# A change to a kernel

A Trainium2 kernel in Tile for eight cores. Each change is traced through the code before it is run; then its result is given, and at the end why.

## The reference

~~~python
import numpy as np
import jax
import jax.numpy as jnp
def _softmax(x, axis=-1):
    return jax.nn.softmax(x, axis=axis)
def _gelu(x):
    return jax.nn.gelu(x, approximate=True)
def _silu(x):
    return jax.nn.silu(x)
def _sigmoid(x):
    return jax.nn.sigmoid(x)
def _layernorm(x, axis=-1, eps=1e-05):
    m = jnp.mean(x, axis=axis, keepdims=True)
    v = jnp.var(x, axis=axis, keepdims=True)
    return (x - m) / jnp.sqrt(v + eps)
def _scatter_add(tgt, idx, src, axis=0):
    return tgt.at[idx].add(src)
def _segment_sum(src, seg, n):
    return jax.ops.segment_sum(src, seg, n)
kernel_name = 'mk_cond_resid_d2_seqx_r8_08b205'
def setup_float32(seed: int=0):
    np.random.seed(seed)
    _w = jnp.asarray
    def _rec_inputs():
        import jax
        import jax.numpy as jnp
        _rk = jax.random.key(0)
        x = -0.0003929 + 0.9999 * jax.random.normal(jax.random.fold_in(_rk, 1), (128, 32, 256), jnp.float32)
        _lenS = 32 - jax.random.randint(jax.random.fold_in(_rk, 7), (128,), 0, max(1, 32 // 4) + 1, jnp.int32)
        _lenS2 = 32 - jax.random.randint(jax.random.fold_in(_rk, 8), (128,), 0, max(1, 32 // 4) + 1, jnp.int32)
        cond_2048 = 0.00782532 + 1.00527 * jax.random.normal(jax.random.fold_in(_rk, 11), (128, 256), jnp.float32)
        return (x, cond_2048)
    x, cond_2048 = _rec_inputs()
    def _L0_cond_setup():
        import jax, jax.numpy as jnp
        import numpy as np
        HEADS = 16
        EPS = 1e-06
        def _rms_norm(x, g):
            xf = x.astype(jnp.float32)
            y = xf * jax.lax.rsqrt(jnp.mean(xf * xf, axis=-1, keepdims=True) + EPS)
            return y.astype(x.dtype) * g
        key = jax.random.key(0)
        ks = jax.random.split(key, 6)
        b, n, dim, emb_dim = (4, 256, 256, 256)
        d_head = dim // HEADS
        return {'x': jax.random.normal(ks[0], (b, n, dim), jnp.float32), 'emb': jax.random.normal(ks[1], (b, 1, emb_dim), jnp.float32), 'W_emb': jax.random.normal(ks[2], (emb_dim, 2 * dim), jnp.float32) * emb_dim ** (-0.5), 'b_emb': jnp.zeros((2 * dim,), jnp.float32), 'g_norm': jnp.ones((dim,), jnp.float32), 'W_qkv': jax.random.normal(ks[3], (dim, 3 * dim), jnp.float32) * dim ** (-0.5), 'g_q': jnp.ones((d_head,), jnp.float32), 'g_k': jnp.ones((d_head,), jnp.float32), 'W_out': jax.random.normal(ks[4], (dim, dim), jnp.float32) * dim ** (-0.5)}
    _L0_cond_all = _L0_cond_setup()
    _L0_cond_in = {k: v for k, v in _L0_cond_all.items() if k in ('W_emb', 'b_emb', 'g_norm', 'W_qkv', 'g_q', 'g_k', 'W_out')}
    del _L0_cond_all
    def _L1_cond_setup():
        import jax, jax.numpy as jnp
        import numpy as np
        B, T, D = (16, 128, 256)
        key = jax.random.key(0)
        k0, k1, k2, k3 = jax.random.split(key, 4)
        scale = 1.0 / np.sqrt(D)
        return {'initial_state': jax.random.normal(k0, (B, D), jnp.float32), 'inputs': jax.random.normal(k1, (B, T, D), jnp.float32), 'W_ih': jax.random.normal(k2, (D, 3 * D), jnp.float32) * scale, 'W_hh': jax.random.normal(k3, (D, 3 * D), jnp.float32) * scale, 'b_ih': jnp.zeros((3 * D,), jnp.float32), 'b_hh': jnp.zeros((3 * D,), jnp.float32)}
    _L1_cond_all = _L1_cond_setup()
    _L1_cond_in = {k: v for k, v in _L1_cond_all.items() if k in ('W_ih', 'W_hh', 'b_ih', 'b_hh')}
    del _L1_cond_all
    return {'x': x, 'cond_2048': cond_2048, 'L0_cond_W_emb': _L0_cond_in['W_emb'], 'L0_cond_b_emb': _L0_cond_in['b_emb'], 'L0_cond_g_norm': _L0_cond_in['g_norm'], 'L0_cond_W_qkv': _L0_cond_in['W_qkv'], 'L0_cond_g_q': _L0_cond_in['g_q'], 'L0_cond_g_k': _L0_cond_in['g_k'], 'L0_cond_W_out': _L0_cond_in['W_out'], 'L1_cond_W_ih': _L1_cond_in['W_ih'], 'L1_cond_W_hh': _L1_cond_in['W_hh'], 'L1_cond_b_ih': _L1_cond_in['b_ih'], 'L1_cond_b_hh': _L1_cond_in['b_hh']}
def reference_float32(x, cond_2048, L0_cond_W_emb, L0_cond_b_emb, L0_cond_g_norm, L0_cond_W_qkv, L0_cond_g_q, L0_cond_g_k, L0_cond_W_out, L1_cond_W_ih, L1_cond_W_hh, L1_cond_b_ih, L1_cond_b_hh):
    import jax
    import jax.numpy as jnp
    def _L0_cond_ref(x, emb, W_emb, b_emb, g_norm, W_qkv, g_q, g_k, W_out):
        import jax, jax.numpy as jnp
        import numpy as np
        HEADS = 16
        EPS = 1e-06
        def _rms_norm(x, g):
            xf = x.astype(jnp.float32)
            y = xf * jax.lax.rsqrt(jnp.mean(xf * xf, axis=-1, keepdims=True) + EPS)
            return y.astype(x.dtype) * g
        b, n, dim = x.shape
        h = HEADS
        d = dim // h
        scale_shift = emb @ W_emb + b_emb
        scale, shift = jnp.split(scale_shift, 2, axis=-1)
        xn = _rms_norm(x, g_norm) * (1.0 + scale) + shift
        qkv = xn @ W_qkv
        qkv = qkv.reshape(b, n, 3, h, d)
        q, k, v = jnp.moveaxis(qkv, 2, 0)
        q = jnp.swapaxes(q, 1, 2)
        k = jnp.swapaxes(k, 1, 2)
        v = jnp.swapaxes(v, 1, 2)
        q = _rms_norm(q, g_q)
        k = _rms_norm(k, g_k)
        logits = jnp.einsum('bhqd,bhkd->bhqk', q, k) * d ** (-0.5)
        attn = jax.nn.softmax(logits, axis=-1)
        o = jnp.einsum('bhqk,bhkd->bhqd', attn, v)
        o = jnp.swapaxes(o, 1, 2).reshape(b, n, dim)
        return o + o @ W_out
    def _L1_cond_ref(initial_state, inputs, W_ih, W_hh, b_ih, b_hh):
        import jax, jax.numpy as jnp
        import numpy as np
        B, T, D = (16, 128, 256)
        def cell(h, x):
            gi = x @ W_ih + b_ih
            gh = h @ W_hh + b_hh
            i_r, i_z, i_n = jnp.split(gi, 3, axis=-1)
            h_r, h_z, h_n = jnp.split(gh, 3, axis=-1)
            r = jax.nn.sigmoid(i_r + h_r)
            z = jax.nn.sigmoid(i_z + h_z)
            n = jnp.tanh(i_n + r * h_n)
            h_new = (1.0 - z) * n + z * h
            return (h_new, h_new)
        xs = jnp.swapaxes(inputs, 0, 1)
        _, hs = jax.lax.scan(cell, initial_state, xs)
        return jnp.swapaxes(hs, 0, 1)
    x = x + _L0_cond_ref(x, cond_2048[:, None, :], L0_cond_W_emb, L0_cond_b_emb, L0_cond_g_norm, L0_cond_W_qkv, L0_cond_g_q, L0_cond_g_k, L0_cond_W_out)
    x = x + _L1_cond_ref(cond_2048, x, L1_cond_W_ih, L1_cond_W_hh, L1_cond_b_ih, L1_cond_b_hh)
    return x
_drawn_inputs = setup_float32
def setup_float32(seed=0):
    import zlib
    import numpy as np
    out = dict(_drawn_inputs(seed))
    spreads = {'L0_cond_b_emb': (0.0, 0.1),
     'L0_cond_g_norm': (1.0, 0.2),
     'L0_cond_g_q': (1.0, 0.2),
     'L0_cond_g_k': (1.0, 0.2),
     'L1_cond_b_ih': (0.0, 0.318),
     'L1_cond_b_hh': (0.0, 0.46)}
    factors = {}
    for name, (base, spread) in spreads.items():
        noise = np.random.default_rng([zlib.crc32(name.encode()), seed]).standard_normal(out[name].shape)
        drawn = base * np.exp(spread * noise) if base else spread * noise
        out[name] = jnp.asarray(drawn.astype(out[name].dtype))
    for name, factor in factors.items():
        out[name] = (out[name] * factor).astype(out[name].dtype)
    return out
def setup_inputs():
    return {k: jnp.asarray(v).astype(jnp.bfloat16) for k, v in setup_float32(0).items()}
def reference(**inputs):
    out = reference_float32(**{k: v.astype(jnp.float32) for k, v in inputs.items()})
    return jax.tree.map(lambda v: v.astype(jnp.bfloat16), out)
~~~

## The kernel

This version passes the check below.

~~~python
import concourse.bass as bass
import concourse.tile as tile
from concourse import mybir
from concourse.masks import make_identity
BF = mybir.dt.bfloat16
F32 = mybir.dt.float32
AF = mybir.ActivationFunctionType
OP = mybir.AluOpType
ET = mybir.EngineType
AX = mybir.AxisListType
def input_shard_spec():
    sh = ("core_a", "core_b", "hbm")
    return {"x": (sh, None, None), "cond_2048": (sh, None)}
def kernel(tc, ins, outs):
    nc = tc.nc
    out = outs[0]
    V_, A_, P_, T_ = nc.vector, nc.scalar, nc.gpsimd, nc.tensor
    def row(ap, n):
        return ap.rearrange("(o n) -> o n", o=1)
    def mm(o, l, r, start, stop=True):
        return T_.matmul(o, lhsT=l, rhs=r, start=start, stop=stop, skip_group_check=True)
    with tc.sbuf_pool(name="sb", bufs=1) as sb, tc.psum_pool(name="ps", bufs=1) as psp, \
            tc.manual_schedule(engines={ET.PE, ET.Activation, ET.DVE, ET.Pool}):
        PS = psp.tile([128, 8, 512], F32, name="PS")
        x_sb = sb.tile([128, 4, 256], BF, name="x_sb")
        cond = sb.tile([16, 256], BF, name="cond")
        wemb = sb.tile([128, 2, 512], BF, name="wemb")
        wqkv = sb.tile([128, 2, 768], BF, name="wqkv")
        wout = sb.tile([128, 2, 256], BF, name="wout")
        wih = sb.tile([128, 2, 768], BF, name="wih")
        whh = sb.tile([128, 2, 768], BF, name="whh")
        bemb = sb.tile([1, 512], BF, name="bemb")
        gn = sb.tile([1, 256], BF, name="gn")
        gqk = sb.tile([1, 2, 16], BF, name="gqk")
        bias2 = sb.tile([2, 768], BF, name="bias2")
        xin = ins["x"][:, :, :].rearrange("(g j) t c -> g t j c", j=4)
        kp = lambda n: ins[n][:, :].rearrange("(k p) n -> p k n", p=128)
        A_.preload_act_table_set("natural_log_exp_and_others")
        for g in range(4):
            nc.sync.dma_start(out=x_sb[32 * g:32 * g + 32], in_=xin[g])
        nc.scalar.dma_start(out=cond[:], in_=ins["cond_2048"][:, :])
        nc.scalar.dma_start(out=wemb[:], in_=kp("L0_cond_W_emb"))
        nc.sync.dma_start(out=wqkv[:], in_=kp("L0_cond_W_qkv"))
        ident = sb.tile([128, 128], BF, name="ident")
        make_identity(nc, ident[:])
        P_.dma_start(out=bemb[:], in_=row(ins["L0_cond_b_emb"][:], 512))
        P_.dma_start(out=gn[:], in_=row(ins["L0_cond_g_norm"][:], 256))
        mask8 = sb.tile([128, 8], BF, name="mask8")
        P_.memset(mask8[:], 1.0)
        P_.affine_select(out=mask8[:], in_=mask8[:], pattern=[[-16, 8]], compare_op=OP.is_ge, fill=0.0, base=0, channel_multiplier=1)
        P_.affine_select(out=mask8[:], in_=mask8[:], pattern=[[16, 8]], compare_op=OP.is_ge, fill=0.0, base=15, channel_multiplier=-1)
        P_.dma_start(out=gqk[:, 0], in_=row(ins["L0_cond_g_q"][:], 16))
        P_.dma_start(out=gqk[:, 1], in_=row(ins["L0_cond_g_k"][:], 16))
        nc.sync.dma_start(out=wout[:], in_=kp("L0_cond_W_out"))
        nc.sync.dma_start(out=wih[:], in_=kp("L1_cond_W_ih"))
        nc.sync.dma_start(out=whh[:], in_=kp("L1_cond_W_hh"))
        P_.dma_start(out=bias2[0:1, :], in_=row(ins["L1_cond_b_ih"][:], 768))
        P_.dma_start(out=bias2[1:2, :], in_=row(ins["L1_cond_b_hh"][:], 768))
        ones = sb.tile([128, 512], BF, name="ones")
        V_.memset(ones[:], 1.0)
        eps = sb.tile([128, 1], F32, name="eps")
        V_.memset(eps[:], 1e-6)
        selc = sb.tile([2, 3], BF, name="selc")
        V_.memset(selc[:], 0.5)
        V_.memset(selc[:, 0:1], 1.0)
        V_.memset(selc[0:1, 1:2], 1.0)
        V_.memset(selc[0:1, 2:3], 0.0)
        bl = sb.tile([128, 4, 32], BF, name="bl")
        V_.memset(bl[:], 0.0)
        trz = sb.tile([128, 32, 2], F32, name="trz")
        P_.memset(trz[:], 0.0)
        def warm(n, cols=128):
            for _ in range(n):
                mm(PS[:, 7, 512 - cols:512], ones[:, 0:128], ones[:, 0:cols], False)
        mm(PS[:, 7, :], ones[:, 0:128], ones[:], True)
        warm(7, 512)
        identh = sb.tile([128, 128], BF, name="identh")
        ident2 = sb.tile([128, 128], BF, name="ident2")
        ident4 = sb.tile([128, 128], BF, name="ident4")
        E32 = sb.tile([32, 4, 128], BF, name="E32")
        mask2 = sb.tile([128, 2, 32], BF, name="mask2")
        mc = sb.tile([128, 2], F32, name="mc")
        idm = sb.tile([128, 2, 128], BF, name="idm")
        wom = sb.tile([128, 2, 2, 256], BF, name="wom")
        wa = sb.tile([128, 2, 768], BF, name="wa")
        G = sb.tile([128, 2, 16], BF, name="G")
        SH = sb.tile([128, 2, 16], BF, name="SH")
        condT = sb.tile([128, 2, 16], BF, name="condT")
        kcol = sb.tile([128, 1], F32, name="kcol")
        cols = sb.tile([128, 4], F32, name="cols")
        gqx = sb.tile([1, 2, 8, 16], BF, name="gqx")
        S = sb.tile([128, 2, 33, 16], BF, name="S")
        Bm = [sb.tile([128, 2, 16], BF, name=f"Bm{i}") for i in range(2)]
        Am = [sb.tile([128, 2, 16], BF, name=f"Am{i}") for i in range(2)]
        tz = [sb.tile([128, 32], F32, name=f"tz{i}") for i in range(2)]
        xm = [sb.tile([128, 2, 256], BF, name=f"xm{i}") for i in range(2)]
        oneh = sb.tile([16, 4, 4, 32], BF, name="oneh")
        SHV = sb.tile([16, 256], BF, name="SHV")
        vt = [sb.tile([128, 2, 256], BF, name=f"vt{i}") for i in range(2)]
        kbd = [sb.tile([128, 16, 2, 32], BF, name=f"kbd{i}") for i in range(2)]
        qn = [sb.tile([128, 2, 256], BF, name=f"qn{i}") for i in range(2)]
        kqs = [sb.tile([128, 4, 256], BF, name=f"kqs{i}") for i in range(2)]
        sq = [sb.tile([128, 4, 256], BF, name=f"sq{i}") for i in range(2)]
        kh = [sb.tile([128, 512], BF, name=f"kh{i}") for i in range(2)]
        lnr = [sb.tile([32, 256], F32, name=f"lnr{i}") for i in range(2)]
        rT = [sb.tile([32, 256], BF, name=f"rT{i}") for i in range(2)]
        ssq = sb.tile([128, 4], F32, name="ssq")
        rr = sb.tile([128, 4], F32, name="rr")
        junk = [sb.tile([128, 256], BF, name=f"junk{i}") for i in range(4)]
        dg = [sb.tile([128, 128], BF, name=f"dg{i}") for i in range(4)]
        pes = [sb.tile([128, 16, 32], BF, name=f"pe{i}") for i in range(4)]
        pts = [sb.tile([128, 16, 32], BF, name=f"pt{i}") for i in range(4)]
        oTs = [sb.tile([128, 2, 2, 4, 32], BF, name=f"oT{i}") for i in range(4)]
        sms = [sb.tile([128, 16], F32, name=f"sm{i}") for i in range(4)]
        rss = [sb.tile([128, 16], F32, name=f"rs{i}") for i in range(4)]
        nms = [sb.tile([128, 4, 4], BF, name=f"nm{i}") for i in range(4)]
        x2T = sb.tile([128, 2, 32, 4, 4], BF, name="x2T")
        bcol = sb.tile([128, 6, 3], F32, name="bcol")
        gir = [sb.tile([128, 8, 2, 16], BF, name=f"gir{i}") for i in range(2)]
        giz = [sb.tile([128, 8, 2, 16], BF, name=f"giz{i}") for i in range(2)]
        gin = [sb.tile([128, 8, 2, 16, 2], BF, name=f"gin{i}") for i in range(2)]
        every = sb.tile([128, 4, 8, 256], BF, name="every")
        stage = sb.tile([128, 4, 256], BF, name="stage")
        for j in range(4):
            if j % 2 == 0:
                A_.activation(junk[j][:], x_sb[:, j], AF.Square, accum_out=ssq[:, j:j + 1])
            else:
                V_.scalar_tensor_tensor(junk[j][:], x_sb[:, j], 1.0, x_sb[:, j], OP.mult, OP.mult, accum_out=ssq[:, j:j + 1])
        A_.activation(rr[:], ssq[:], AF.Ln, scale=1.0 / 256, bias=eps[:])
        A_.activation(rr[:], rr[:], AF.Exp, scale=-0.5)
        pm = PS[:, 3]
        for k in range(2):
            mm(pm[:, k * 16:k * 16 + 16], cond[:, k * 128:k * 128 + 128], ident[0:16, 0:16], k == 0)
        V_.tensor_copy(condT[:], pm[:, 0:32].rearrange("p (k b) -> p k b", k=2))
        for m in range(2):
            mm(pm[:, 128 + m:129 + m], gn[:, m * 128:m * 128 + 128], ones[0:1, 0:1], False)
        for m in range(4):
            o = pm[:, 64 + m * 16:80 + m * 16]
            mm(o, bemb[:, m * 128:m * 128 + 128], ones[0:1, 0:16], False)
            for k in range(2):
                mm(o, wemb[:, k, m * 128:m * 128 + 128], condT[:, k], False)
        V_.tensor_copy(oneh[:], ident[0:16, 0:16].rearrange("b (g j) -> b j g", j=4).unsqueeze(3).to_broadcast([16, 4, 4, 32]))
        for i in range(4):
            V_.tensor_copy(bl[:, i, 8 * i:8 * i + 8], mask8[:])
        for j in range(4):
            V_.tensor_scalar_mul(dg[j][:], ident[:], rr[:, j:j + 1])
            h, j2 = j // 2, j % 2
            for k in range(2):
                mm(PS[:, 4 * h, k * 256 + j2 * 128:k * 256 + j2 * 128 + 128], x_sb[:, j, k * 128:k * 128 + 128], dg[j][:], j2 == 0 and k == 0)
        V_.tensor_copy(SH[:], pm[:, 96:128].rearrange("p (m b) -> p m b", m=2))
        V_.tensor_copy(cols[:, 0:2], pm[:, 128:130])
        V_.scalar_tensor_tensor(G[:], pm[:, 64:96].rearrange("p (m b) -> p m b", m=2), 1.0, cols[:, 0:2].unsqueeze(2).to_broadcast([128, 2, 16]), OP.add, OP.mult)
        def bc(a, h):
            return a.rearrange("p (g j) -> p j g", j=4)[:, 2 * h:2 * h + 2].unsqueeze(3).to_broadcast([128, 2, 4, 32])
        tok = lambda a: a.rearrange("p (j g t) -> p j g t", j=2, g=4)
        def kq_c0(i):
            return (256 if i < 2 else 0) + (i % 2) * 128
        def pkq(h, i):
            return PS[:, 4 * h + 1 + i // 2, (i % 2) * 256:(i % 2) * 256 + 256]
        def shift_mm(h, w):
            for i in (2 * w, 2 * w + 1):
                for k in range(2):
                    mm(tok(pkq(h, i)), wqkv[:, k, kq_c0(i):kq_c0(i) + 128], bc(SH[:, k], h), i % 2 == 0 and k == 0)
        def modulate(h):
            for k in range(2):
                V_.tensor_tensor(tok(xm[h][:, k]), tok(PS[:, 4 * h, k * 256:k * 256 + 256]), bc(G[:, k], h), OP.mult)
        def kq_mm(h, w):
            for i in (2 * w, 2 * w + 1):
                for k in range(2):
                    mm(pkq(h, i), wqkv[:, k, kq_c0(i):kq_c0(i) + 128], xm[h][:, k], False)
        def kq_ev(h, w):
            kq = kqs[h][:, 2 * w:2 * w + 2]
            A_.copy(kq, PS[:, 4 * h + 1 + w].rearrange("p (i n) -> p i n", i=2))
            (V_ if h == 0 else P_).tensor_tensor(sq[h][:, 2 * w:2 * w + 2], kq, kq, OP.mult)
        def ss_mm(h, w):
            for i in (2 * w, 2 * w + 1):
                mm(PS[0:32, 4 * h + 3, 0:256], bl[:, i], sq[h][:, i], i == 0)
        def rsq(h):
            A_.activation(lnr[h][:], PS[0:32, 4 * h + 3, 0:256], AF.Ln, scale=1.0 / 16, bias=eps[0:32])
            A_.activation(rT[h][:], lnr[h][:], AF.Exp, scale=-0.5)
        def rb_mm(h):
            for i in range(4):
                mm(pkq(h, i), E32[:, i], rT[h][:], i % 2 == 0)
        def normed(h):
            V_.scalar_tensor_tensor(kh[h][:], kqs[h][:, 0:2].rearrange("p i n -> p (i n)"), kcol[:], PS[:, 4 * h + 1], OP.mult, OP.mult)
            V_.tensor_tensor(kbd[h][:], kh[h][:].rearrange("p (b k) -> p b k", k=32).unsqueeze(2).to_broadcast([128, 16, 2, 32]), mask2[:].unsqueeze(1).to_broadcast([128, 16, 2, 32]), OP.mult)
            V_.tensor_tensor(qn[h][:].rearrange("p i n -> p (i n)"), kqs[h][:, 2:4].rearrange("p i n -> p (i n)"), PS[:, 4 * h + 2], OP.mult)
        def v_mm(h):
            pv = PS[:, 4 * h]
            for j2 in range(2):
                o = pv[:, j2 * 256:j2 * 256 + 256]
                for k in range(2):
                    mm(o, xm[h][:, k, j2 * 128:j2 * 128 + 128], wqkv[:, k, 512:768], j2 == 0 and k == 0)
                mm(o, oneh[:, 2 * h + j2].rearrange("b g t -> b (g t)"), SHV[:], False)
        def v_ev(h):
            A_.copy(vt[h][:], PS[:, 4 * h].rearrange("p (j c) -> p j c", j=2))
        def regs(j):
            h, j2 = j // 2, j % 2
            b0, cb = 4 * h, 128 * j2
            return h, j2, b0, cb, PS[:, b0:b0 + 4, cb:cb + 128]
        def att_a(j):
            h, j2, b0, cb, Lb = regs(j)
            pe, nm = pes[j], nms[j]
            for half in range(2):
                for g in range(4):
                    for r in range(4):
                        rows = slice(32 * r, 32 * r + 32)
                        mm(PS[32 * g:32 * g + 32, b0 + r, cb + half * 64:cb + half * 64 + 64], qn[h][rows, half, j2 * 128 + g * 32:j2 * 128 + g * 32 + 32],
                           kbd[h][rows, half * 8 + j2 * 4 + g].rearrange("p s k -> p (s k)"), half == 0)
            for u in range(2):
                v = Lb[:, 2 * u:2 * u + 2].rearrange("p r (h k) -> p r h k", k=32)
                V_.tensor_reduce(nm[:, 2 * u:2 * u + 2], v, op=OP.max, axis=AX.X, negate=True)
            for u in range(2):
                for r in (2 * u, 2 * u + 1):
                    mm(Lb[:, r].rearrange("p (h k) -> p h k", k=32), ident[:], nm[:, r].unsqueeze(2).to_broadcast([128, 4, 32]), False)
                hs = slice(8 * u, 8 * u + 8)
                A_.activation(pe[:, hs].rearrange("p (r h) k -> p r (h k)", r=2), Lb[:, 2 * u:2 * u + 2], AF.Exp)
        def att_b(j):
            h, j2, b0, cb, Lb = regs(j)
            pe, pt, sm, rs = pes[j], pts[j], sms[j], rss[j]
            for u in range(2):
                hs = slice(8 * u, 8 * u + 8)
                V_.tensor_reduce(sm[:, hs], pe[:, hs], op=OP.add, axis=AX.X)
                V_.reciprocal(rs[:, hs], sm[:, hs])
                P_.tensor_tensor(pe[:, hs], pe[:, hs], rs[:, hs].unsqueeze(2).to_broadcast([128, 8, 32]), OP.mult)
        def att_c(j):
            h, j2, b0, cb, Lb = regs(j)
            pe, pt, oT = pes[j], pts[j], oTs[j]
            for u in range(2):
                hs = slice(8 * u, 8 * u + 8)
                V_.transpose(pt[:, hs].rearrange("p h k -> p (h k)"), pe[:, hs].rearrange("p h k -> p (h k)"))
            ptv = pt[:].rearrange("p (r f s) x -> p r f (s x)", r=4, f=2)
            for half in range(2):
                for r in range(4):
                    h0 = half * 128 + r * 32
                    for g in range(4):
                        rows = slice(32 * g, 32 * g + 32)
                        mm(PS[32 * r:32 * r + 32, b0 + g, cb + half * 64:cb + half * 64 + 64], vt[h][rows, j2, h0:h0 + 32], ptv[rows, r, half], half == 0)
            oTv = oT[:].rearrange("p f s g x -> p g (f s) x")
            for u in range(2):
                A_.copy(oTv[:, 2 * u:2 * u + 2], PS[:, b0 + 2 * u:b0 + 2 * u + 2, cb:cb + 128].rearrange("p g (h x) -> p g h x", x=32))
            X = PS[:, b0 + 3 - j2, 256:512].rearrange("p (m n) -> p m n", m=2)
            for m in range(2):
                mm(X[:, m], x_sb[:, j, m * 128:m * 128 + 128], ident[:], m == 0)
            for m in range(2):
                for s in range(2):
                    mm(X[:, m], idm[:, s], oT[:, m, s].rearrange("p g x -> p (g x)"), False)
                for half in range(2):
                    for s in range(2):
                        mm(X[:, m], wom[:, s, half, m * 128:m * 128 + 128], oT[:, half, s].rearrange("p g x -> p (g x)"), False)
            A_.copy(x2T[:, :, :, :, j].rearrange("p m t g -> p m g t"), X.rearrange("p m (g t) -> p m g t", g=4))
        shift_mm(0, 0)
        modulate(0)
        kq_mm(0, 0)
        shift_mm(0, 1)
        kq_mm(0, 1)
        modulate(1)
        V_.tensor_copy(gqx[:], gqk[:].unsqueeze(2).to_broadcast([1, 2, 8, 16]))
        kq_ev(0, 0)
        shift_mm(1, 0)
        kq_mm(1, 0)
        ss_mm(0, 0)
        kq_ev(0, 1)
        shift_mm(1, 1)
        kq_mm(1, 1)
        ss_mm(0, 1)
        kq_ev(1, 0)
        rsq(0)
        for s in range(2):
            mm(PS[:, 3, 256 + s:257 + s], gqx[:, s].rearrange("o h d -> o (h d)"), ones[0:1, 0:1], s == 0)
        V_.tensor_copy(cols[:, 2:4], PS[:, 3, 256:258])
        V_.scalar_tensor_tensor(kcol[:], cols[:, 2:3], 0.25, cols[:, 3:4], OP.mult, OP.mult)
        for k in range(2):
            mm(PS[0:16, 7, 256:512], SH[:, k], wqkv[:, k, 512:768], k == 0)
        V_.tensor_copy(SHV[:], PS[0:16, 7, 256:512])
        V_.tensor_copy(E32[:].rearrange("p i (h d) -> p (i h) d", d=16), ident[0:32, 0:32].unsqueeze(2).to_broadcast([32, 32, 16]))
        V_.tensor_reduce(mc[:], mask8[:].rearrange("p (a s) -> p s a", s=2), op=OP.add, axis=AX.X)
        V_.tensor_copy(mask2[:], mc[:].unsqueeze(2).to_broadcast([128, 2, 32]))
        rb_mm(0)
        kq_ev(1, 1)
        v_mm(0)
        ss_mm(1, 0)
        ss_mm(1, 1)
        normed(0)
        v_ev(0)
        rsq(1)
        rb_mm(1)
        att_a(0)
        normed(1)
        att_a(1)
        v_mm(1)
        v_ev(1)
        for s in range(2):
            V_.tensor_scalar_mul(idm[:, s], ident[:], mc[:, s:s + 1])
            V_.tensor_scalar_mul(wom[:, s], wout[:], mc[:, s:s + 1])
        att_b(0)
        att_a(2)
        att_c(0)
        att_b(1)
        att_a(3)
        att_c(1)
        att_b(2)
        att_b(3)
        att_c(2)
        att_c(3)
        A_.preload_act_table_set("exp_and_others")
        V_.tensor_scalar_mul(wa[:], whh[:], 0.5)
        V_.tensor_scalar_mul(S[:, :, 0], condT[:], -2.0)
        V_.tensor_scalar_mul(Bm[0][:], condT[:], 2.0)
        V_.tensor_scalar_mul(identh[:], ident[:], -0.5)
        V_.tensor_scalar_mul(ident2[:], ident[:], 2.0)
        V_.tensor_scalar_mul(ident4[:], ident[:], 4.0)
        R = PS[:, 0, 0:32]
        Z = PS[:, 1, 0:32]
        N = PS[:, 2, 0:64]
        so = PS[:, 2, 64:128]
        nn = PS[:, 2, 128:160]
        for m in range(6):
            mm(PS[:, 4, 3 * m:3 * m + 3], bias2[:, m * 128:m * 128 + 128], selc[:], m == 0)
        V_.tensor_copy(bcol[:], PS[:, 4, 0:18].rearrange("p (m s) -> p m s", s=3))
        for i in range(2):
            for c in range(2):
                V_.tensor_copy(gin[i][:, :, c, :, 0], bcol[:, 4 + c, 2:3].unsqueeze(2).to_broadcast([128, 8, 16]))
        gsl = lambda gate: PS[:, (3, 5, 6)[gate], 0:256].rearrange("p (c t b) -> p c t b", c=2, t=8)
        def gi_mm(g, gate):
            for c in range(2):
                m = slice(gate * 256 + c * 128, gate * 256 + c * 128 + 128)
                for k in range(2):
                    mm(gsl(gate)[:, c], wih[:, k, m], x2T[:, k, g * 8:(g + 1) * 8].rearrange("p t g j -> p t (g j)"), c == 0 and k == 0)
        def gi_ev(g, gate):
            o = (gir, giz, gin)[gate][g % 2]
            o = (o[:, :, :, :, 1] if gate == 2 else o[:]).rearrange("p t c b -> p c t b")
            s = 1 if gate == 2 else 0
            if gate == 0:
                for c in range(2):
                    A_.activation(o[:, c], gsl(gate)[:, c], AF.Identity, bias=bcol[:, gate * 2 + c, s:s + 1])
            else:
                V_.tensor_tensor(o, gsl(gate), bcol[:, gate * 2:gate * 2 + 2, s:s + 1].unsqueeze(3).to_broadcast([128, 2, 8, 16]), OP.add)
        def inject(t, gate):
            p, tl = (t // 8) % 2, t % 8
            mm((R, Z, N)[gate], (ident2, ident2, ident4)[gate][:], (gir, giz, gin)[gate][p][:, tl], True)
        def hmm(t, gate, W, v):
            for c in range(2):
                m = slice(gate * 256 + c * 128, gate * 256 + c * 128 + 128)
                for k in range(2):
                    if gate < 2:
                        mm((R, Z)[gate][:, c * 16:c * 16 + 16], W[:, k, m], v[:, k, :], False)
                    else:
                        mm(N[:, c * 32:c * 32 + 32].rearrange("p (b s) -> p b s", s=2), W[:, k, m],
                           v[:, k, :].unsqueeze(2).to_broadcast([128, 16, 2]), False)
        v3 = lambda a: a.rearrange("p (c b) -> p c b", c=2)
        with tc.collective(replica_groups=[list(range(8))], shared_outs=[every[:]], sems=4) as cc:
            def out_pe(c):
                for m in range(2):
                    o = PS[:, 4, m * 128:m * 128 + 128]
                    mm(o, x2T[:, m, c * 8:c * 8 + 8].rearrange("p t g j -> p (t g j)"), ident[:], m == 0)
                    mm(o, S[:, m, c * 8 + 1:c * 8 + 9, :].rearrange("p t b -> p (t b)"), identh[:], False)
            def out_ev(c):
                A_.copy(stage[:, c], PS[:, 4, 0:256])
            def out_send(c):
                cc.remote_dma_broadcast_einops(every[:, c], stage[:, c], remote_sem=cc.sems[c], repeat="R p f -> S p R f")
                cc.wait_inc(cc.sems[c], 16, acquire=[every[:, c]])
                for t in range(8):
                    nc.sync.dma_start(out=out[:, c * 8 + t, :].rearrange("(r b) e -> b r e", r=8), in_=every[t * 16:t * 16 + 16, c])
            for gate in range(3):
                gi_mm(0, gate)
            for gate in range(3):
                gi_ev(0, gate)
            fill = {}
            def put(t, *fs):
                fill.setdefault(t, []).extend(fs)
            for c in range(1, 4):
                b = 8 * (c - 1)
                for gate in range(3):
                    put(b + 1 + gate, lambda c=c, gate=gate: gi_mm(c, gate), lambda c=c, gate=gate: gi_ev(c, gate))
            for c in range(3):
                b = 8 * c + 8
                put(b, lambda c=c: out_pe(c), lambda c=c: out_ev(c))
                put(b + 1, lambda c=c: out_send(c))
            for t in range(32):
                put(t, lambda: warm(4))
            for t in range(32):
                q = t % 2
                inject(t, 0)
                if t > 0:
                    hmm(t, 0, wa, Am[q])
                inject(t, 1)
                if t > 0:
                    hmm(t, 1, wa, Am[q])
                hmm(t, 0, whh, Bm[q])
                inject(t, 2)
                if t > 0:
                    hmm(t, 2, wa, Am[q])
                hmm(t, 2, whh, Bm[q])
                hmm(t, 1, whh, Bm[q])
                A_.activation(trz[:, :, 1], R, AF.Tanh, scale=0.25)
                A_.activation(tz[q][:], Z, AF.Tanh, scale=-0.25)
                V_.tensor_tensor_scan(so, trz[:].rearrange("p a s -> p (a s)"), N, 0.0, OP.mult, OP.add)
                An = Am[1 - q][:]
                Bn = Bm[1 - q][:]
                V_.scalar_tensor_tensor(An, v3(tz[q][:]), 1.0, S[:, :, t], OP.subtract, OP.mult)
                A_.activation(nn, so.rearrange("p (a s) -> p a s", s=2)[:, :, 1], AF.Tanh, scale=0.25)
                V_.scalar_tensor_tensor(Bn, v3(tz[q][:]), 1.0, v3(nn), OP.add, OP.mult)
                for f in fill.get(t, []):
                    f()
                V_.scalar_tensor_tensor(S[:, :, t + 1], An, -0.5, Bn, OP.mult, OP.subtract)
            out_pe(3)
            out_ev(3)
            out_send(3)
~~~

## The check

Each version is built for the chip and then run in the instruction-level simulator with its race detector on. The run must end, and the outputs must be finite and agree with the reference within bounds. A version can fail by a data race, a semaphore race, a deadlock, NaN or inf, wrong values, a read of memory that it has not written, or a refusal by the build. The simulator fills memory that was never written with NaN and refuses most reads of bytes that still belong to an earlier tile. Tile gives a tile its slot at its first write; tiles of one tag take their slots in the order in which the code first writes them, while other ready work may be reordered; a deadlock over slots is found when the kernel is built. The race detector takes semaphore waits and drains, with what follows from them, as order. Queue order serves between TensorE's matmuls and transposes, except in the row-tile case below; on another engine it does not order a compute instruction's write after an earlier compute instruction's read, whatever the distance. It also counts as data races, when nothing orders them, two engines on one PSUM bank and 32-partition quadrant, reads included; two matmuls from different row tiles of one tiling mode into one bank and quadrant; and two Pool instructions in which different Q7 cores both read or both write the same 16 partitions, the cores being counted from each operand's start partition. A wait on an engine's compute instruction covers its earlier compute instructions. Most reads of SBUF or PSUM bytes last written under another tensor's name are refused, padding included.

## Change 1, to the kernel above

~~~diff
--- before.py
+++ after.py
@@ -35,12 +35,12 @@
         bias2 = sb.tile([2, 768], BF, name="bias2")
         xin = ins["x"][:, :, :].rearrange("(g j) t c -> g t j c", j=4)
         kp = lambda n: ins[n][:, :].rearrange("(k p) n -> p k n", p=128)
-        A_.preload_act_table_set("natural_log_exp_and_others")
         for g in range(4):
-            nc.sync.dma_start(out=x_sb[32 * g:32 * g + 32], in_=xin[g])
-        nc.scalar.dma_start(out=cond[:], in_=ins["cond_2048"][:, :])
+            (nc.sync, nc.scalar)[g % 2].dma_start(out=x_sb[32 * g:32 * g + 32], in_=xin[g])
+        nc.sync.dma_start(out=cond[:], in_=ins["cond_2048"][:, :])
         nc.scalar.dma_start(out=wemb[:], in_=kp("L0_cond_W_emb"))
         nc.sync.dma_start(out=wqkv[:], in_=kp("L0_cond_W_qkv"))
+        A_.preload_act_table_set("natural_log_exp_and_others")
         ident = sb.tile([128, 128], BF, name="ident")
         make_identity(nc, ident[:])
         P_.dma_start(out=bemb[:], in_=row(ins["L0_cond_b_emb"][:], 512))
@@ -51,11 +51,11 @@
         P_.affine_select(out=mask8[:], in_=mask8[:], pattern=[[16, 8]], compare_op=OP.is_ge, fill=0.0, base=15, channel_multiplier=-1)
         P_.dma_start(out=gqk[:, 0], in_=row(ins["L0_cond_g_q"][:], 16))
         P_.dma_start(out=gqk[:, 1], in_=row(ins["L0_cond_g_k"][:], 16))
+        P_.dma_start(out=bias2[0:1, :], in_=row(ins["L1_cond_b_ih"][:], 768))
+        P_.dma_start(out=bias2[1:2, :], in_=row(ins["L1_cond_b_hh"][:], 768))
         nc.sync.dma_start(out=wout[:], in_=kp("L0_cond_W_out"))
         nc.sync.dma_start(out=wih[:], in_=kp("L1_cond_W_ih"))
         nc.sync.dma_start(out=whh[:], in_=kp("L1_cond_W_hh"))
-        P_.dma_start(out=bias2[0:1, :], in_=row(ins["L1_cond_b_ih"][:], 768))
-        P_.dma_start(out=bias2[1:2, :], in_=row(ins["L1_cond_b_hh"][:], 768))
         ones = sb.tile([128, 512], BF, name="ones")
         V_.memset(ones[:], 1.0)
         eps = sb.tile([128, 1], F32, name="eps")
@@ -80,8 +80,6 @@
         E32 = sb.tile([32, 4, 128], BF, name="E32")
         mask2 = sb.tile([128, 2, 32], BF, name="mask2")
         mc = sb.tile([128, 2], F32, name="mc")
-        idm = sb.tile([128, 2, 128], BF, name="idm")
-        wom = sb.tile([128, 2, 2, 256], BF, name="wom")
         wa = sb.tile([128, 2, 768], BF, name="wa")
         G = sb.tile([128, 2, 16], BF, name="G")
         SH = sb.tile([128, 2, 16], BF, name="SH")
@@ -96,7 +94,7 @@
         xm = [sb.tile([128, 2, 256], BF, name=f"xm{i}") for i in range(2)]
         oneh = sb.tile([16, 4, 4, 32], BF, name="oneh")
         SHV = sb.tile([16, 256], BF, name="SHV")
-        vt = [sb.tile([128, 2, 256], BF, name=f"vt{i}") for i in range(2)]
+        vt = [sb.tile([128, 2, 2, 8, 2, 16], BF, name=f"vt{i}") for i in range(2)]
         kbd = [sb.tile([128, 16, 2, 32], BF, name=f"kbd{i}") for i in range(2)]
         qn = [sb.tile([128, 2, 256], BF, name=f"qn{i}") for i in range(2)]
         kqs = [sb.tile([128, 4, 256], BF, name=f"kqs{i}") for i in range(2)]
@@ -110,7 +108,7 @@
         dg = [sb.tile([128, 128], BF, name=f"dg{i}") for i in range(4)]
         pes = [sb.tile([128, 16, 32], BF, name=f"pe{i}") for i in range(4)]
         pts = [sb.tile([128, 16, 32], BF, name=f"pt{i}") for i in range(4)]
-        oTs = [sb.tile([128, 2, 2, 4, 32], BF, name=f"oT{i}") for i in range(4)]
+        oTs = [sb.tile([128, 2, 4, 32], BF, name=f"oT{i}") for i in range(4)]
         sms = [sb.tile([128, 16], F32, name=f"sm{i}") for i in range(4)]
         rss = [sb.tile([128, 16], F32, name=f"rs{i}") for i in range(4)]
         nms = [sb.tile([128, 4, 4], BF, name=f"nm{i}") for i in range(4)]
@@ -121,6 +119,17 @@
         gin = [sb.tile([128, 8, 2, 16, 2], BF, name=f"gin{i}") for i in range(2)]
         every = sb.tile([128, 4, 8, 256], BF, name="every")
         stage = sb.tile([128, 4, 256], BF, name="stage")
+        for i in range(2):
+            P_.memset(vt[i][:], 0.0)
+        V_.tensor_copy(E32[:].rearrange("p i (h d) -> p (i h) d", d=16), ident[0:32, 0:32].unsqueeze(2).to_broadcast([32, 32, 16]))
+        V_.tensor_copy(oneh[:], ident[0:16, 0:16].rearrange("b (g j) -> b j g", j=4).unsqueeze(3).to_broadcast([16, 4, 4, 32]))
+        V_.tensor_scalar_mul(identh[:], ident[:], -0.5)
+        V_.tensor_scalar_mul(ident2[:], ident[:], 2.0)
+        V_.tensor_scalar_mul(ident4[:], ident[:], 4.0)
+        for i in range(4):
+            V_.tensor_copy(bl[:, i, 8 * i:8 * i + 8], mask8[:])
+        V_.tensor_reduce(mc[:], mask8[:].rearrange("p (a s) -> p s a", s=2), op=OP.add, axis=AX.X)
+        V_.tensor_copy(mask2[:], mc[:].unsqueeze(2).to_broadcast([128, 2, 32]))
         for j in range(4):
             if j % 2 == 0:
                 A_.activation(junk[j][:], x_sb[:, j], AF.Square, accum_out=ssq[:, j:j + 1])
@@ -139,9 +148,7 @@
             mm(o, bemb[:, m * 128:m * 128 + 128], ones[0:1, 0:16], False)
             for k in range(2):
                 mm(o, wemb[:, k, m * 128:m * 128 + 128], condT[:, k], False)
-        V_.tensor_copy(oneh[:], ident[0:16, 0:16].rearrange("b (g j) -> b j g", j=4).unsqueeze(3).to_broadcast([16, 4, 4, 32]))
-        for i in range(4):
-            V_.tensor_copy(bl[:, i, 8 * i:8 * i + 8], mask8[:])
+        warm(8)
         for j in range(4):
             V_.tensor_scalar_mul(dg[j][:], ident[:], rr[:, j:j + 1])
             h, j2 = j // 2, j % 2
@@ -171,7 +178,7 @@
         def kq_ev(h, w):
             kq = kqs[h][:, 2 * w:2 * w + 2]
             A_.copy(kq, PS[:, 4 * h + 1 + w].rearrange("p (i n) -> p i n", i=2))
-            (V_ if h == 0 else P_).tensor_tensor(sq[h][:, 2 * w:2 * w + 2], kq, kq, OP.mult)
+            V_.tensor_tensor(sq[h][:, 2 * w:2 * w + 2], kq, kq, OP.mult)
         def ss_mm(h, w):
             for i in (2 * w, 2 * w + 1):
                 mm(PS[0:32, 4 * h + 3, 0:256], bl[:, i], sq[h][:, i], i == 0)
@@ -193,20 +200,23 @@
                     mm(o, xm[h][:, k, j2 * 128:j2 * 128 + 128], wqkv[:, k, 512:768], j2 == 0 and k == 0)
                 mm(o, oneh[:, 2 * h + j2].rearrange("b g t -> b (g t)"), SHV[:], False)
         def v_ev(h):
-            A_.copy(vt[h][:], PS[:, 4 * h].rearrange("p (j c) -> p j c", j=2))
+            for s in range(2):
+                A_.copy(vt[h][:, s, :, :, s].rearrange("p j a d -> p (j a) d"), PS[:, 4 * h].rearrange("p (a s d) -> p a s d", s=2, d=16)[:, :, s])
         def regs(j):
             h, j2 = j // 2, j % 2
             b0, cb = 4 * h, 128 * j2
             return h, j2, b0, cb, PS[:, b0:b0 + 4, cb:cb + 128]
-        def att_a(j):
+        def att_l(j):
             h, j2, b0, cb, Lb = regs(j)
-            pe, nm = pes[j], nms[j]
             for half in range(2):
                 for g in range(4):
                     for r in range(4):
                         rows = slice(32 * r, 32 * r + 32)
                         mm(PS[32 * g:32 * g + 32, b0 + r, cb + half * 64:cb + half * 64 + 64], qn[h][rows, half, j2 * 128 + g * 32:j2 * 128 + g * 32 + 32],
-                           kbd[h][rows, half * 8 + j2 * 4 + g].rearrange("p s k -> p (s k)"), half == 0)
+                           kbd[h][rows, half * 8 + j2 * 4 + g].rearrange("p s k -> p (s k)"), half == 0 and j2 == 0)
+        def att_a(j):
+            h, j2, b0, cb, Lb = regs(j)
+            pe, nm = pes[j], nms[j]
             for u in range(2):
                 v = Lb[:, 2 * u:2 * u + 2].rearrange("p r (h k) -> p r h k", k=32)
                 V_.tensor_reduce(nm[:, 2 * u:2 * u + 2], v, op=OP.max, axis=AX.X, negate=True)
@@ -229,70 +239,72 @@
             for u in range(2):
                 hs = slice(8 * u, 8 * u + 8)
                 V_.transpose(pt[:, hs].rearrange("p h k -> p (h k)"), pe[:, hs].rearrange("p h k -> p (h k)"))
-            ptv = pt[:].rearrange("p (r f s) x -> p r f (s x)", r=4, f=2)
+            ptv = pt[:].rearrange("p (r f s) x -> p r f s x", r=4, f=2)
             for half in range(2):
-                for r in range(4):
-                    h0 = half * 128 + r * 32
-                    for g in range(4):
-                        rows = slice(32 * g, 32 * g + 32)
-                        mm(PS[32 * r:32 * r + 32, b0 + g, cb + half * 64:cb + half * 64 + 64], vt[h][rows, j2, h0:h0 + 32], ptv[rows, r, half], half == 0)
-            oTv = oT[:].rearrange("p f s g x -> p g (f s) x")
-            for u in range(2):
-                A_.copy(oTv[:, 2 * u:2 * u + 2], PS[:, b0 + 2 * u:b0 + 2 * u + 2, cb:cb + 128].rearrange("p g (h x) -> p g h x", x=32))
+                for s in range(2):
+                    for r in range(4):
+                        for g in range(4):
+                            rows = slice(32 * g, 32 * g + 32)
+                            mm(PS[32 * r:32 * r + 32, b0 + g, cb + half * 32:cb + half * 32 + 32], vt[h][rows, s, j2, half * 4 + r].rearrange("p s d -> p (s d)"),
+                               ptv[rows, r, half, s], half == 0 and s == 0)
+            A_.copy(oT[:].rearrange("p f g x -> p g f x"), PS[:, b0:b0 + 4, cb:cb + 64].rearrange("p g (f x) -> p g f x", x=32))
             X = PS[:, b0 + 3 - j2, 256:512].rearrange("p (m n) -> p m n", m=2)
             for m in range(2):
                 mm(X[:, m], x_sb[:, j, m * 128:m * 128 + 128], ident[:], m == 0)
             for m in range(2):
-                for s in range(2):
-                    mm(X[:, m], idm[:, s], oT[:, m, s].rearrange("p g x -> p (g x)"), False)
+                mm(X[:, m], ident[:], oT[:, m].rearrange("p g x -> p (g x)"), False)
                 for half in range(2):
-                    for s in range(2):
-                        mm(X[:, m], wom[:, s, half, m * 128:m * 128 + 128], oT[:, half, s].rearrange("p g x -> p (g x)"), False)
+                    mm(X[:, m], wout[:, half, m * 128:m * 128 + 128], oT[:, half].rearrange("p g x -> p (g x)"), False)
             A_.copy(x2T[:, :, :, :, j].rearrange("p m t g -> p m g t"), X.rearrange("p m (g t) -> p m g t", g=4))
         shift_mm(0, 0)
+        shift_mm(0, 1)
         modulate(0)
         kq_mm(0, 0)
-        shift_mm(0, 1)
         kq_mm(0, 1)
         modulate(1)
-        V_.tensor_copy(gqx[:], gqk[:].unsqueeze(2).to_broadcast([1, 2, 8, 16]))
         kq_ev(0, 0)
         shift_mm(1, 0)
-        kq_mm(1, 0)
         ss_mm(0, 0)
         kq_ev(0, 1)
+        kq_mm(1, 0)
+        ss_mm(0, 1)
+        rsq(0)
         shift_mm(1, 1)
         kq_mm(1, 1)
-        ss_mm(0, 1)
+        for k in range(2):
+            mm(PS[0:16, 7, 256:512], SH[:, k], wqkv[:, k, 512:768], k == 0)
+        V_.tensor_copy(gqx[:], gqk[:].unsqueeze(2).to_broadcast([1, 2, 8, 16]))
+        V_.tensor_copy(SHV[:], PS[0:16, 7, 256:512])
         kq_ev(1, 0)
-        rsq(0)
         for s in range(2):
             mm(PS[:, 3, 256 + s:257 + s], gqx[:, s].rearrange("o h d -> o (h d)"), ones[0:1, 0:1], s == 0)
+        for m in range(6):
+            mm(PS[:, 3, 258 + 3 * m:261 + 3 * m], bias2[:, m * 128:m * 128 + 128], selc[:], False)
         V_.tensor_copy(cols[:, 2:4], PS[:, 3, 256:258])
         V_.scalar_tensor_tensor(kcol[:], cols[:, 2:3], 0.25, cols[:, 3:4], OP.mult, OP.mult)
-        for k in range(2):
-            mm(PS[0:16, 7, 256:512], SH[:, k], wqkv[:, k, 512:768], k == 0)
-        V_.tensor_copy(SHV[:], PS[0:16, 7, 256:512])
-        V_.tensor_copy(E32[:].rearrange("p i (h d) -> p (i h) d", d=16), ident[0:32, 0:32].unsqueeze(2).to_broadcast([32, 32, 16]))
-        V_.tensor_reduce(mc[:], mask8[:].rearrange("p (a s) -> p s a", s=2), op=OP.add, axis=AX.X)
-        V_.tensor_copy(mask2[:], mc[:].unsqueeze(2).to_broadcast([128, 2, 32]))
+        V_.tensor_copy(bcol[:], PS[:, 3, 258:276].rearrange("p (m s) -> p m s", s=3))
+        for i in range(2):
+            for c in range(2):
+                P_.tensor_copy(gin[i][:, :, c, :, 0], bcol[:, 4 + c, 2:3].unsqueeze(2).to_broadcast([128, 8, 16]))
         rb_mm(0)
+        v_mm(0)
         kq_ev(1, 1)
-        v_mm(0)
+        normed(0)
         ss_mm(1, 0)
         ss_mm(1, 1)
-        normed(0)
         v_ev(0)
         rsq(1)
+        A_.preload_act_table_set("exp_and_others")
+        att_l(0)
+        att_l(1)
         rb_mm(1)
+        v_mm(1)
         att_a(0)
         normed(1)
+        v_ev(1)
         att_a(1)
-        v_mm(1)
-        v_ev(1)
-        for s in range(2):
-            V_.tensor_scalar_mul(idm[:, s], ident[:], mc[:, s:s + 1])
-            V_.tensor_scalar_mul(wom[:, s], wout[:], mc[:, s:s + 1])
+        att_l(2)
+        att_l(3)
         att_b(0)
         att_a(2)
         att_c(0)
@@ -303,24 +315,14 @@
         att_b(3)
         att_c(2)
         att_c(3)
-        A_.preload_act_table_set("exp_and_others")
         V_.tensor_scalar_mul(wa[:], whh[:], 0.5)
         V_.tensor_scalar_mul(S[:, :, 0], condT[:], -2.0)
         V_.tensor_scalar_mul(Bm[0][:], condT[:], 2.0)
-        V_.tensor_scalar_mul(identh[:], ident[:], -0.5)
-        V_.tensor_scalar_mul(ident2[:], ident[:], 2.0)
-        V_.tensor_scalar_mul(ident4[:], ident[:], 4.0)
         R = PS[:, 0, 0:32]
         Z = PS[:, 1, 0:32]
         N = PS[:, 2, 0:64]
         so = PS[:, 2, 64:128]
         nn = PS[:, 2, 128:160]
-        for m in range(6):
-            mm(PS[:, 4, 3 * m:3 * m + 3], bias2[:, m * 128:m * 128 + 128], selc[:], m == 0)
-        V_.tensor_copy(bcol[:], PS[:, 4, 0:18].rearrange("p (m s) -> p m s", s=3))
-        for i in range(2):
-            for c in range(2):
-                V_.tensor_copy(gin[i][:, :, c, :, 0], bcol[:, 4 + c, 2:3].unsqueeze(2).to_broadcast([128, 8, 16]))
         gsl = lambda gate: PS[:, (3, 5, 6)[gate], 0:256].rearrange("p (c t b) -> p c t b", c=2, t=8)
         def gi_mm(g, gate):
             for c in range(2):
@@ -378,7 +380,7 @@
                 put(b, lambda c=c: out_pe(c), lambda c=c: out_ev(c))
                 put(b + 1, lambda c=c: out_send(c))
             for t in range(32):
-                put(t, lambda: warm(4))
+                put(t, lambda: warm(6))
             for t in range(32):
                 q = t % 2
                 inject(t, 0)
~~~

### Trace

1. Hunks in order.
 - Prologue: the four `x_sb` loads alternate sync and scalar, `cond` moves to sync, the first table preload follows the scalar DMAs, and the `bias2` loads, issued by Pool, come earlier in the text, with Pool's own order unchanged.
 - Tiles: `idm` and `wom` go. `vt` becomes [128,2,2,8,2,16] and `oTs` becomes [128,2,4,32].
 - Pool memsets of `vt` are added. `E32`, `oneh`, `identh`, `ident2`, `ident4`, `bl`, `mc` and `mask2` are built earlier on Vector.
 - `warm(8)` is added in bank 7.
 - `sq[1]` is computed on Vector.
 - `v_ev` becomes two strided copies.
 - `att_a` is split into `att_l` and `att_a`, with the start flag `half == 0 and j2 == 0`.
 - `att_c` accumulates over `s` into 32 columns per half, and uses `ident` and `wout` directly.
 - The sequence is reordered. The `bias2` matmuls go to bank 3 columns 258:276, and the `gin` constants are copied by Pool.
 - The second preload moves to just after `rsq(1)`, and the loop runs `warm(6)`.

2. Early builds. Is anything read before its writer? `ident` comes from `make_identity` and `mask8` from the Pool `affine_select` lines, both written above the moved Vector lines. `bl` has its zero memset on Vector before the four `tensor_copy` lines. `mask2` follows `mc`. Every dependency points backwards in program order, so in-order engines form no cycle. The `x_sb` and `cond` loads only change issuing queue; their readers wait on completion.

3. `vt` memset. Its operand has six dims, but they are one contiguous run of 1024 elements per partition. Whether the builder folds them is not printed; nothing shown refuses a contiguous tile. Pool to SBUF is legal.

4. `v_ev`. The output `vt[h][:, s, :, :, s]` has strides j 256, a 32, d 1. Since 256 = 8*32, `(j a)` merges into 16 steps of 32. The input column a*32+s*16+d with a in 0..15 gives the same order, j = a//8. For s=0 the copy fills the first 16 of each 32 and the rest stays zero from Pool; for s=1 the second 16. The Pool write and ACT write overlap in bytes of `vt`, so they are ordered, and every byte of `vt` is written.

5. `att_c` values. `vt[h][rows, s, j2, half*4+r]` is [32,32], covering channels half*128+32r..+31 with only head s nonzero. `ptv[rows, r, half, s]` is the head index 4r+2f+s, which matches the layout that the `att_l` columns half*64+s*32 give to `pe`. Summing s=0 and s=1 therefore puts each head into its own 16 partitions. For half=0, s=0 the start clears bank b0+g × quadrant r and overwrites columns cb..cb+31; s=1 adds. For half=1 at cb+32 the bits are clear, so s=0 overwrites and s=1 adds. The `oT` copy reads exactly cb:cb+64 of four banks, all written. `oT[:, m]` is channels by (g x), so `ident` and `wout[:, half, ...]` give o and o@W_out without masks.

6. Row tiles. In `att_l` row tile r always writes bank b0+r; in `att_c` row tile g always writes bank b0+g. No bank and quadrant gets two row tiles inside either loop, nor between `att_l(0)` and `att_l(1)`. Earlier K=32 or smaller writes from row tile 0 in banks 1, 2 and 3 (`rb_mm(0)`, `gqx`, `bias2`) are followed by Vector reads; `att_l(0)` needs the later `normed(0)` outputs, which orders them. In banks 5 and 6 `normed(1)` does the same. Bank 4's `oneh` matmul is row tile 0, as is `att_l(2)` there.

7. Does the missing start at j2=1 accumulate onto old bits? `att_l(0)` half 0 starts in every bank 0..3 × quadrant 0..3, clearing the whole 2 KiB bank there; it then writes only columns 0:128. `att_l(1)` follows directly, so columns 128:256 are clear and it overwrites. `att_l(2)` and `att_l(3)` likewise touch banks 4..7. The next starts in banks 0..3 come in `att_c(0)`, after the `nm` matmuls of `att_a(1)`; those in banks 4..7 come in `att_c(2)`, after `att_a(3)`. The Trainium skill's PSUM page says a start clears bits, not data, so exp still reads intact logits.

8. Data under `att_l(0)`. Bank 0 holds v until `v_ev(0)`, which precedes it. Banks 1 and 2 are read by `normed(0)`, and bank 3 by `rsq(0)`, `cols` and `bcol`, all earlier. Bank 4 holds `v_mm(1)`, read by `v_ev(1)` before `att_l(2)`. Bank 7's sums are read by `rsq(1)` before it.

9. Read against read. Vector's reduce of `att_a(1)` in banks 0 and 1 no longer has an intervening matmul after ACT's Exp of `att_a(0)` on the same banks. Could both read one bank together? The skill's PSUM page counts that as a collision. Both are accesses of the one tensor `PS`, and Tile serializes any same-bank pair of two engines within a tensor. The same holds for `att_a(3)` against Exp of `att_a(2)` in banks 4..7. It closes on that tracking, not on queue order.

10. Bank 3 group. `gqx` s=0 starts over all four quadrants; s=1 and the six `bias2` matmuls at 258, 261, ..., 273 carry no start, land on clear bits and overwrite. `rsq(0)` read columns 0:256 earlier in program order on the same bank. `bcol` reads 258:276, exactly 18 written columns. Pool reads `bcol`, which is SBUF, so it touches no PSUM. It writes `gin[..., 0]` while `gi_ev` later writes `[..., 1]`: different bytes, and all Pool compute operands start at partition 0.

11. Other groups. `ss_mm(0,0)` starts and `ss_mm(0,1)` adds; between them come only banks 5 and reads. The SHV matmul starts in bank 7 quadrant 0 and is copied before `ss_mm(1,0)`. `shift_mm(0,1)` starts bank 2 before `kq_mm(0,1)` adds. `rb_mm` restarts banks 1, 2 and later 5, 6 after their `kq_ev`. `warm(8)` adds onto the started bank 7 with finite values that nobody reads.

12. Tables. After `rsq(1)` the only functions are Exp, Tanh, Copy and Identity; no Ln remains, so `exp_and_others` serves. `rsq(1)` itself runs before the switch.

13. Forecast. No certain fault appears. The riskiest new access is Vector's `tensor_reduce` of `att_a(1)` beside ACT's Exp of `att_a(0)` in one bank, closed by same-bank serialization within `PS`; next is the start flag of `att_l`, closed by the clear of j2=0. A small doubt stays on the six-dim memset. The version is expected to pass.

Verdict before the run: it passes the check (chance of passing: 82 in 100).

### Result

The version passed the check.

## Why change 1 passed

A near version gave wrong values:

~~~text
AssertionError: relative error 1.453402e-01 > 2e-2
assert 0.14534017024954513 < 0.02
~~~

From that version to this one:

~~~diff
--- before.py
+++ after.py
@@ -214,5 +214,5 @@
                         rows = slice(32 * r, 32 * r + 32)
                         mm(PS[32 * g:32 * g + 32, b0 + r, cb + half * 64:cb + half * 64 + 64], qn[h][rows, half, j2 * 128 + g * 32:j2 * 128 + g * 32 + 32],
-                           kbd[h][rows, half * 8 + j2 * 4 + g].rearrange("p s k -> p (s k)"), half == 0)
+                           kbd[h][rows, half * 8 + j2 * 4 + g].rearrange("p s k -> p (s k)"), half == 0 and j2 == 0)
         def att_a(j):
             h, j2, b0, cb, Lb = regs(j)
~~~

The place most likely to break is the logits of j2=0. `att_l(0)` and `att_l(1)` now run back to back into banks 0..3, and `att_a(0)` adds the negated maxima later, by matmuls whose start argument is `False`. Those additions need the written-bits of columns 0:128 to be still set.

The Trainium skill's PSUM page gives the rule: a start clears the bits, not the data, over the whole 2 KiB bank on each quadrant that it writes, and a matmul without start overwrites where the bit is clear.

The line `half == 0 and j2 == 0` keeps this right. Only `att_l(0)` and `att_l(2)` start. The j2=1 matmuls overwrite on bits already clear in columns 128:256 and leave columns 0:128 marked.

The near version has `half == 0`. There `att_l(1)` clears the bits of 0:128, so the negated maxima replace the logits and, for each query, every key of a head gets the same weight; `att_l(3)` does the same to `att_l(2)`. That matches a finite result with `relative error 1.453402e-01 > 2e-2`; the intermediate values are not printed.

In the kernel before the change, `half == 0` was safe because `att_a(0)` issued its additions before the matmuls of `att_a(1)`.

On a chip. No chip run of this version is shown, and a pass in the simulator leaves that open.

The trace in hindsight. The forecast was right. Step 7 decided it: it asks which start clears which columns, and follows the bits up to the additions in `att_a(1)` and `att_a(3)`. Step 13 ranks the Vector and ACT accesses of one bank above this flag, while the near version's run shows the flag to be what breaks the values. Step 3 rested on unprinted handling of the six-dim `memset`; the pass settles that the build takes it. The pass also settles the doubt of step 9 for the detector.

To carry over. When matmuls of two accumulation groups in one bank are moved together ahead of a later addition without start, check that no start in that bank and quadrant comes between a group's first write and its last addition, whichever columns that start writes.
